# Rotary attention, snake convolutions, residual convolutions and four-direction selective scan on images

A Trainium2 kernel in Tile, and a series of changes to it. Each change is traced through the code, then its result is given.

The kernel keeps two images of 128 channels by 64 by 64 pixels in `g.xa` and applies four layers to them in place, up to the last direction of the last layer, whose result goes to `out`. The last layer, `layer3`, normalises each image into `xns[b]` in 8 blocks of 512 pixels, then runs a selective scan in four directions, 64 blocks in all. Per block, TensorE does the projections, ScalarE the `AF.Exp` of `expo` with `am` as its per-partition scale, VectorE the recurrence in `scan`, and GpSimd part of the products; `hl` carries the state from one block to the next. Tiles come from tagged pools with one to eight slots, and the framework derives the waits between engines from which instruction writes and which reads each tile. Inside `tc.manual_schedule()` the code interleaves the stages of several blocks, and `next_norm` normalises the second image while the first is scanned.

## The inputs

The reference program's inputs, by name, type and shape:

~~~text
x: float32 [2, 128, 64, 64]
L0_conv_gn_w: float32 [128]
L0_conv_gn_b: float32 [128]
L0_conv_w_qkv: float32 [384, 128]
L0_conv_b_qkv: float32 [384]
L0_conv_w_proj: float32 [128, 128]
L0_conv_b_proj: float32 [128]
L1_conv_cv1_w: float32 [64, 128, 3, 3]
L1_conv_cv1_g: float32 [64]
L1_conv_cv1_b: float32 [64]
L1_conv_conv0_w: float32 [128, 64, 9, 9]
L1_conv_conv0_g: float32 [128]
L1_conv_conv0_b: float32 [128]
L1_conv_offx_w: float32 [18, 64, 3, 3]
L1_conv_offx_b: float32 [18]
L1_conv_offx_g: float32 [18]
L1_conv_offx_beta: float32 [18]
L1_conv_dscx_w: float32 [128, 64, 9]
L1_conv_dscx_b: float32 [128]
L1_conv_gnx_g: float32 [128]
L1_conv_gnx_b: float32 [128]
L1_conv_offy_w: float32 [18, 64, 3, 3]
L1_conv_offy_b: float32 [18]
L1_conv_offy_g: float32 [18]
L1_conv_offy_beta: float32 [18]
L1_conv_dscy_w: float32 [128, 64, 9]
L1_conv_dscy_b: float32 [128]
L1_conv_gny_g: float32 [128]
L1_conv_gny_b: float32 [128]
L1_conv_fuse_w: float32 [128, 384, 1, 1]
L1_conv_fuse_g: float32 [128]
L1_conv_fuse_b: float32 [128]
L2_conv_w1: float32 [128, 128, 3, 3]
L2_conv_b1: float32 [128]
L2_conv_w2: float32 [128, 128, 3, 3]
L2_conv_b2: float32 [128]
L3_conv_ln_w: float32 [128]
L3_conv_ln_b: float32 [128]
L3_conv_W_in: float32 [512, 128]
L3_conv_conv_w: float32 [256, 1, 4]
L3_conv_conv_b: float32 [256]
L3_conv_W_xp: float32 [40, 256]
L3_conv_W_dt: float32 [256, 8]
L3_conv_b_dt: float32 [256]
L3_conv_A_log: float32 [256, 16]
L3_conv_Dp: float32 [256]
L3_conv_W_out: float32 [128, 256]
L3_conv_W_fuse: float32 [128, 512]
L3_conv_b_fuse: float32 [128]
~~~

## The kernel

This version passes the check below. Parts that the changes do not touch are left out, as marked.

~~~python
from contextlib import ExitStack
import numpy as np
import concourse.bass as bass
import concourse.tile as tile
from concourse import mybir
from concourse.masks import make_identity
from concourse._compat import with_exitstack
F32 = mybir.dt.float32
F16 = mybir.dt.float16
BF16 = mybir.dt.bfloat16
F32R = mybir.dt.float32r
I32 = mybir.dt.int32
AF = mybir.ActivationFunctionType
ALU = mybir.AluOpType
AX = mybir.AxisListType
PSUM = bass.MemoryType.PSUM
P = 128
NB = 2
HW = 64
L = HW * HW
BLK = 512
NBLK = L // BLK
RB = BLK // HW
NH = 4
CH = P // NH
K9 = 9
KC = K9 // 2
HP = HW + 2
H8 = HW + 2 * KC
N_STATE = 16
DTR = 8
VEC = [
# ... lines 33 to 39 left out
VI = {n: i for i, n in enumerate(VEC)}
class Ctx:
    pass
def interior(g, b, r0=0, rows=HW):
    return g.xa[:, b, 1 + r0 : 1 + r0 + rows, 1 : 1 + HW]
def columns(g, b, w0, n):
    return g.xa[:, b, 1 : 1 + HW, 1 + w0 : 1 + w0 + n].rearrange("p h w -> p w h")
def img(t):
    return t.rearrange("p (r w) -> p r w", w=HW)
def vec(g, name):
    i = VI[name]
    return g.vecs[:, i : i + 1]
def group_affine(g, sm, ps_tile, mv, grp, gamma, beta, eps, unbias):
    nc = g.nc
    nc.tensor.matmul(ps_tile[:, 0:1], grp, mv[:, 0:1], start=True, stop=True)
    mg = sm.tile([P, 1], F32, name="ga_mg")
    nc.vector.tensor_copy(mg, ps_tile[:, 0:1])
    dm = sm.tile([P, 1], F32, name="ga_dm")
    nc.vector.tensor_sub(dm, mv[:, 0:1], mg)
    vt = sm.tile([P, 1], F32, name="ga_vt")
    nc.vector.scalar_tensor_tensor(vt, dm, dm, mv[:, 1:2], ALU.mult, ALU.add)
    nc.tensor.matmul(ps_tile[:, 1:2], grp, vt, start=True, stop=True)
    sd = sm.tile([P, 1], F32, name="ga_sd")
    nc.scalar.activation(sd, ps_tile[:, 1:2], AF.Sqrt, bias=eps, scale=unbias)
    rs = sm.tile([P, 1], F32, name="ga_rs")
    nc.vector.reciprocal(rs, sd)
    sc = sm.tile([P, 1], F32, name="ga_sc")
    nc.vector.tensor_mul(sc, rs, gamma)
    tm = sm.tile([P, 1], F32, name="ga_tm")
    nc.vector.tensor_mul(tm, mg, sc)
    sh = sm.tile([P, 1], F32, name="ga_sh")
    nc.vector.tensor_sub(sh, beta, tm)
    return sc, sh
def flat(ap):
    return ap.rearrange("p r w -> p (r w)")
def layer0(g, I):
    nc, tc = g.nc, g.tc
    with ExitStack() as ctx:
        w = ctx.enter_context(tc.tile_pool(name="l0w", bufs=1))
        dr = ctx.enter_context(tc.tile_pool(name="l0dr", bufs=1, space=bass.MemoryType.DRAM))
        wv = w.tile([P, P], F32, name="wv")
        nc.scalar.dma_start(wv, I["wvT"])
        bv = w.tile([P, P], F32, name="bv")
        nc.scalar.dma_start(bv, I["bv"].partition_broadcast(P))
        wp3 = w.tile([96, NH, P], F32, name="wp3")
        nc.scalar.dma_start(wp3, I["wproj3"])
        flag = w.tile([1, 1], I32, name="flag")
        qd = [dr.tile([P, L], F32, name=f"qd{b}") for b in range(NB)]
        kd = [dr.tile([P, L], F32, name=f"kd{b}") for b in range(NB)]
        with ExitStack() as pctx:
            pw = pctx.enter_context(tc.tile_pool(name="l0pw", bufs=1))
            sm = pctx.enter_context(tc.tile_pool(name="l0psm", bufs=2))
            cp = pctx.enter_context(tc.tile_pool(name="l0cp", bufs=3))
            psq = pctx.enter_context(tc.tile_pool(name="l0psq", bufs=3, space=PSUM))
            psg = pctx.enter_context(tc.tile_pool(name="l0psg", bufs=2, space=PSUM))
            wqk = pw.tile([P, 4, P], F32, name="wqk")
            nc.scalar.dma_start(wqk, I["wqkT"])
            grp = pw.tile([P, P], F32, name="grp")
            nc.scalar.dma_start(grp, I["grp_mod"])
            hsel = pw.tile([P, NH], F32, name="hsel")
            nc.scalar.dma_start(hsel, I["hsel"])
            top = pw.tile([P, NB, 2, NBLK], F32, name="top")
            for b in range(NB):
                st = sm.tile([P, NBLK, 6], F32, name="st")
                for k in range(NBLK):
                    nc.vector.bn_stats(st[:, k, :], interior(g, b, k * RB, RB).rearrange("p r w -> p r w"))
                mv = sm.tile([P, 2], F32, name="mv")
                nc.vector.bn_aggr(mv, st.rearrange("p k s -> p (k s)"))
                pg = psg.tile([P, BLK], F32, name="pm")
# ... lines 109 to 113 left out
                for k in range(NBLK):
                    cols = slice(k * BLK, (k + 1) * BLK)
                    xv = interior(g, b, k * RB, RB)
                    cs = cp.tile([P, 2, BLK], F32, name="cs")
                    nc.sync.dma_start(cs, I["cossin"][:, :, cols])
                    for j, (n1, dst) in enumerate((("bq", qd[b]), ("bk", kd[b]))):
                        pq = psq.tile([P, 2, BLK], F32, name="pq")
                        for i in range(2):
                            nc.tensor.matmul(pq[:, i, :], wqk[:, 2 * j + i, :], xv, start=True, stop=True)
                        t1 = sm.tile([P, BLK], F32, name="rt1")
                        nc.vector.scalar_tensor_tensor(t1, pq[:, 0, :], vec(g, n1), cs[:, 0, :], ALU.add, ALU.mult)
                        t2 = sm.tile([P, BLK], F32, name="rt2")
                        nc.vector.scalar_tensor_tensor(t2, pq[:, 1, :], vec(g, n1 + "s"), cs[:, 1, :], ALU.add, ALU.mult)
                        t3 = cp.tile([P, BLK], F32, name="rt3")
# ... lines 128 to 130 left out
            t4 = pw.tile([P, NB, 2], F32, name="t4")
            nc.vector.tensor_reduce(t4, top, AX.X, ALU.max)
            nc.vector.tensor_mul(t4, t4, t4)
            pn = psg.tile([P, BLK], F32, name="pm")
# ... lines 135 to 138 left out
            hn = pw.tile([1, NB, 2, NH], F32, name="hn")
            nc.vector.tensor_copy(hn.rearrange("p b j h -> p (b j h)"), pn[0:1, : NB * 2 * NH])
            pr = pw.tile([1, NB, NH], F32, name="pr")
            nc.vector.tensor_mul(pr, hn[:, :, 0, :], hn[:, :, 1, :])
            ok = pw.tile([1, NB, NH], F32, name="ok")
            nc.vector.tensor_scalar(ok, pr, 81.0, None, ALU.is_lt)
            okm = pw.tile([1, 1], F32, name="okm")
# ... lines 146 to 152 left out
def project_v(g, b, wv, bv, v3, sm, ps_tile):
    nc = g.nc
    nc.gpsimd.memset(v3[:, :, :, 3 * CH :], 1.0)
    for k in range(NBLK):
        xf = sm.tile([P, BLK], F32, name="xf")
# ... lines 158 to 163 left out
        v32 = sm.tile([P, 4, NH, CH], F32, name="v32")
# ... lines 165 to 175 left out
def attend(g, wv, bv, wp3, qd, kd):
    nc, tc = g.nc, g.tc
    NS = L // P
    GR = 2
    with ExitStack() as ctx:
        kp = ctx.enter_context(tc.tile_pool(name="l0kp", bufs=2))
        qp = ctx.enter_context(tc.tile_pool(name="l0qp", bufs=2))
        vp = ctx.enter_context(tc.tile_pool(name="l0vp", bufs=2))
        sm = ctx.enter_context(tc.tile_pool(name="l0asm", bufs=2))
        ep = ctx.enter_context(tc.tile_pool(name="l0ep", bufs=8))
        pss = ctx.enter_context(tc.tile_pool(name="l0pss", bufs=3, space=PSUM))
        psa = ctx.enter_context(tc.tile_pool(name="l0psa", bufs=2, space=PSUM))
        k4, v3, q4 = {}, {}, {}
        def load_k(b):
            k4[b] = kp.tile([P, NH, NS // 4, P], F32, name="k4")
            for h in range(NH):
                src = kd[b][h * CH : (h + 1) * CH, :].rearrange("p (j r m) -> p j r m", r=4, m=P)
                for r in range(4):
                    nc.sync.dma_start(k4[b][r * CH : (r + 1) * CH, h], src[:, :, r, :])
        def load_q(b, h):
            q4[b, h] = qp.tile([P, L], F32, name="q4")
            for r in range(4):
                nc.sync.dma_start(q4[b, h][r * CH : (r + 1) * CH, :], qd[b][h * CH : (h + 1) * CH, :])
        def load_v(b):
            v3[b] = vp.tile([P, NS, NH, P], BF16, name="v3")
            project_v(g, b, wv, bv, v3[b], sm, lambda: pss.tile([P, GR, BLK], F32, name="ps")[:, 0, :])
        def scores(group):
            ps = pss.tile([P, GR, BLK], F32, name="ps")
            for i, (b, h, qb, kb) in enumerate(group):
                rows = slice((kb % 4) * CH, (kb % 4 + 1) * CH)
                nc.tensor.matmul(
                    ps[:, i, :], k4[b][rows, h, kb // 4, :], q4[b, h][rows, qb * BLK : (qb + 1) * BLK],
                    start=True, stop=True,
                )
            e = ep.tile([P, GR, BLK], F16, name="e16")
            n = len(group)
            nc.scalar.activation(e[:, :n, :], ps[:, :n, :], AF.Exp)
            return e
        acc = None
        def weigh(group, e):
            nonlocal acc
            for i, (b, h, qb, kb) in enumerate(group):
                if kb == 0:
                    acc = psa.tile([P, BLK], F32, name="acc")
                nc.tensor.matmul(acc, v3[b][:, kb, h, :], e[:, i, :], start=(kb == 0), stop=(kb == NS - 1))
                if kb == NS - 1:
                    done.append((b, h, qb, normalise(acc)))
        def normalise(acc):
            rec = sm.tile([96, BLK], F32, name="rec")
            nc.vector.reciprocal(rec[0:32], acc[96:128])
            nc.vector.tensor_copy(rec[32:64], rec[0:32])
            nc.vector.tensor_copy(rec[64:96], rec[0:32])
            an = sm.tile([96, BLK], F32, name="an")
            nc.vector.tensor_tensor(an, acc[0:96], rec, ALU.mult)
            return an
        def project(b, h, qb, an):
            pp = pss.tile([P, GR, BLK], F32, name="ps")
            nc.tensor.matmul(pp[:, 0, :], wp3[:, h, :], an, start=True, stop=True)
            xv = interior(g, b, qb * RB, RB)
            if h == 0:
                nc.vector.scalar_tensor_tensor(xv, img(pp[:, 0, :]), vec(g, "b_proj"), xv, ALU.add, ALU.add)
            else:
                nc.vector.tensor_add(xv, xv, img(pp[:, 0, :]))
# ... lines 239 to 267 left out
def attend_any(g, wv, bv, wp3, qd, kd):
    nc, tc = g.nc, g.tc
    NS = L // P
    with ExitStack() as ctx:
        big = ctx.enter_context(tc.tile_pool(name="l0big", bufs=1))
        sm = ctx.enter_context(tc.tile_pool(name="l0sm", bufs=2))
        at = ctx.enter_context(tc.tile_pool(name="l0at", bufs=2))
        pss = ctx.enter_context(tc.tile_pool(name="l0ps2", bufs=2, space=PSUM))
        pst = ctx.enter_context(tc.tile_pool(name="l0pst", bufs=2, space=PSUM))
        pso = ctx.enter_context(tc.tile_pool(name="l0pso", bufs=1, space=PSUM))
        id16 = big.tile([P, P], F16, name="id16")
        nc.vector.tensor_copy(id16, g.ident)
        for b in range(NB):
            qr = big.tile([P, L], F32, name="qr")
            kr = big.tile([P, L], F32, name="kr")
            nc.sync.dma_start(qr, qd[b])
            nc.sync.dma_start(kr, kd[b])
            v3 = big.tile([P, NS, NH, P], BF16, name="v3s")
            project_v(g, b, wv, bv, v3, sm, lambda: pss.tile([P, 2, BLK], F32, name="ps")[:, 0, :])
            def scores(qt, h):
                rows = slice(h * CH, (h + 1) * CH)
                s16 = at.tile([P, L], F16, name="s16")
                mx = sm.tile([P, 4], F32, name="mx")
                for j in range(4):
                    ps = pss.tile([P, 2, BLK], F32, name="ps")
# ... lines 293 to 306 left out
                nm16 = sm.tile([P, 1], F16, name="nm16")
                with nc.allow_low_precision("the reference's softmax is in float16"):
                    nc.vector.tensor_reduce(nm16, mx, AX.X, ALU.max, negate=True)
                nm = sm.tile([P, 1], F32, name="nm")
                nc.vector.tensor_scalar(nm, nm16, 8.0, None, ALU.add)
                e16 = at.tile([P, L], F16, name="e16s")
                return s16, nm, e16
            for qt in range(NS):
                aT = sm.tile([96, NH, P], F32, name="aT")
                for h in range(NH):
                    s16, nm, e16 = scores(qt, h)
                    nc.scalar.activation(e16, s16, AF.Exp, bias=nm)
                    pt = at.tile([P, NS, P], F16, name="pt")
                    for j in range(4):
                        pp = pst.tile([P, 8, P], F16, name="pp")
# ... lines 322 to 325 left out
                    po = pso.tile([P, P], F32, name="po")
                    for s in range(NS):
                        nc.tensor.matmul(po, v3[:, s, h, :], pt[:, s, :], start=(s == 0), stop=(s == NS - 1))
                    rec = sm.tile([96, P], F32, name="recs")
# ... lines 330 to 332 left out
                pp = pso.tile([P, P], F32, name="pm")
# ... lines 334 to 337 left out
def layer1(g, I):
    nc, tc = g.nc, g.tc
    with ExitStack() as ctx:
        big = ctx.enter_context(tc.tile_pool(name="l1big", bufs=1))
        sm = ctx.enter_context(tc.tile_pool(name="l1sm", bufs=2))
        hr = big.tile([P, H8, H8], F32, name="hr")
        fu = big.tile([P, NB, L], F32, name="fu")
        cum = big.tile([50, L], F32, name="cum")
        dsw = big.tile([P, 2, K9, P], F32, name="dsw")
        for b in range(NB):
            nc.scalar.dma_start(dsw[64 * b : 64 * b + 64], I["dscT"])
        grp = big.tile([P, P], F32, name="grp1")
        nc.scalar.dma_start(grp, I["grp_div"])
        fw = big.tile([P, 3, P], F32, name="fw")
        nc.scalar.dma_start(fw, I["fuseT"])
        with ExitStack() as actx:
            a = actx.enter_context(tc.tile_pool(name="l1a", bufs=1))
            ps = actx.enter_context(tc.tile_pool(name="l1ps", bufs=2, space=PSUM))
            cw = a.tile([P, 9, 64], F32, name="cw")
            nc.sync.dma_start(cw, I["cv1T"])
            w0 = a.tile([P, 81, P], F32, name="w0")
# ... lines 359 to 361 left out
            ow = a.tile([P, 9, 50], F32, name="ow")
            nc.scalar.dma_start(ow, I["offT"])
            ov = a.tile([50, 3], F32, name="ov")
            nc.scalar.dma_start(ov, I["offv"])
            cmat = a.tile([50, 50], F32, name="cmat")
            nc.scalar.dma_start(cmat, I["cum"])
            ob = a.tile([50, 1], F32, name="ob")
            nc.vector.scalar_tensor_tensor(ob, ov[:, 0:1], ov[:, 1:2], ov[:, 2:3], ALU.mult, ALU.add)
            hz = a.tile([P, H8, H8], F32, name="hz")
            nc.gpsimd.memset(hz, 0.0)
            for k in range(NBLK):
                r0 = k * RB
                pc = ps.tile([P, BLK], F32, name="pc")
# ... lines 375 to 394 left out
            for k in range(NBLK):
                r0 = k * RB
                pc = ps.tile([P, BLK], F32, name="pc")
# ... lines 398 to 404 left out
                th = sm.tile([50, BLK], F32, name="th")
                nc.scalar.activation(th, pc[:50, :], AF.Tanh, bias=ob, scale=ov[:, 0:1])
                pu = ps.tile([P, BLK], F32, name="pc")
                nc.tensor.matmul(pu[:50, :], cmat, th, start=True, stop=True)
                nc.vector.tensor_copy(cum[:, k * BLK : (k + 1) * BLK], pu[:50, :])
            for k in range(NBLK):
                r0 = k * RB
                acc = [ps.tile([P, BLK], F32, name=f"acc{b}") for b in range(NB)]
# ... lines 413 to 420 left out
                for b in range(NB):
                    o = sm.tile([P, BLK], F32, name="osil")
                    nc.scalar.activation(o, acc[b], AF.Silu, bias=vec(g, "conv0_b"), scale=vec(g, "conv0_g"))
                    pf = ps.tile([P, BLK], F32, name="pf")
                    nc.tensor.matmul(pf, fw[:, 0, :], o, start=True, stop=True)
                    nc.vector.tensor_copy(fu[:, b, k * BLK : (k + 1) * BLK], pf)
        with ExitStack() as bctx:
            bp = bctx.enter_context(tc.tile_pool(name="l1b", bufs=1))
            wk = bctx.enter_context(tc.tile_pool(name="l1wk", bufs=4))
            ps = bctx.enter_context(tc.tile_pool(name="l1ps2", bufs=2, space=PSUM))
            sel = bp.tile([50, K9, NB, 64], F32, name="sel")
# ... lines 432 to 438 left out
            dvec = bp.tile([P, K9], F32, name="dvec")
# ... lines 440 to 442 left out
            for di, nm in enumerate(("x", "y")):
                rows = slice(32 * di, 32 * di + 2 * K9)
                oraw = bp.tile([P, NB, L], F32, name="oraw")
                st = sm.tile([P, NB, NBLK, 6], F32, name="st1")
                for k in range(NBLK):
# ... lines 448 to 450 left out
                    for d in sorted(range(-KC, KC + 1), key=lambda d: -abs(d)):
                        hat = bp.tile([50, BLK], F32, name=f"hat{d + KC}")
# ... lines 453 to 455 left out
                    acc = [ps.tile([P, BLK], F32, name=f"acd{b}") for b in range(NB)]
                    order = sorted(range(K9), key=lambda t: -abs(t - KC))
                    for t in order:
                        kk = t - KC
                        feat = None
                        for d in range(-abs(kk), abs(kk) + 1):
# ... lines 462 to 466 left out
                            bc = ps.tile([P, BLK], F32, name="bc")
# ... lines 468 to 471 left out
                            if feat is None:
                                feat = wk.tile([P, RB, HW], F32, name="feat")
                                nc.vector.tensor_tensor(feat, img(bc), hv, ALU.mult)
                            else:
                                pd = wk.tile([P, RB, HW], F32, name="pd")
# ... lines 477 to 486 left out
                    for b in range(NB):
                        nc.scalar.activation(oraw[:, b, cols], acc[b], AF.Identity, bias=vec(g, f"dsc{nm}_b"))
                        nc.vector.bn_stats(st[:, b, k, :], oraw[:, b, cols])
                for b in range(NB):
                    mv = sm.tile([P, 2], F32, name="mv1")
                    nc.vector.bn_aggr(mv, st[:, b].rearrange("p k s -> p (k s)"))
                    pg = ps.tile([P, BLK], F32, name="pf")
                    sc, sh = group_affine(g, sm, pg, mv, grp, vec(g, f"gn{nm}_g"), vec(g, f"gn{nm}_b"), g.eps5, 1.0)
                    for k in range(NBLK):
                        cols = slice(k * BLK, (k + 1) * BLK)
                        o = sm.tile([P, BLK], F32, name="osil2")
                        nc.scalar.activation(o, oraw[:, b, cols], AF.Silu, bias=sh, scale=sc)
                        pf = ps.tile([P, BLK], F32, name="pf")
                        nc.tensor.matmul(pf, fw[:, 1 + di, :], o, start=True, stop=True)
                        nc.vector.tensor_add(fu[:, b, cols], fu[:, b, cols], pf)
            for b in range(NB):
                for k in range(2):
                    cols = slice(k * L // 2, (k + 1) * L // 2)
                    nc.scalar.activation(fu[:, b, cols], fu[:, b, cols], AF.Silu, bias=vec(g, "fuse_b"), scale=vec(g, "fuse_g"))
            for b in range(NB):
                st = sm.tile([P, NBLK, 6], F32, name="st2")
                for k in range(NBLK):
                    nc.vector.bn_stats(st[:, k, :], fu[:, b, k * BLK : (k + 1) * BLK])
                mv = sm.tile([P, 2], F32, name="mv2")
                nc.vector.bn_aggr(mv, st.rearrange("p k s -> p (k s)"))
                nmean = sm.tile([P, 1], F32, name="nmean")
                nc.vector.tensor_scalar(nmean, mv[:, 0:1], -1.0, None, ALU.mult)
                den = sm.tile([P, 1], F32, name="den")
                nc.vector.tensor_scalar(den, mv[:, 1:2], 4.0 * L / (L - 1.0), 4.0e-4, ALU.mult, ALU.add)
                inv = sm.tile([P, 1], F32, name="inv")
                nc.vector.reciprocal(inv, den)
                for k in range(NBLK // 2):
                    cols = slice(k * 2 * BLK, (k + 1) * 2 * BLK)
                    e = sm.tile([P, 2 * BLK], F32, name="gate")
                    nc.scalar.activation(e, fu[:, b, cols], AF.Square, bias=nmean)
                    nc.scalar.activation(e, e, AF.Sigmoid, bias=g.half, scale=inv)
                    nc.vector.tensor_mul(e, e, fu[:, b, cols])
                    xv = interior(g, b, k * 2 * RB, 2 * RB)
                    nc.gpsimd.tensor_add(xv, xv, img(e))
def layer2(g, I):
    nc, tc = g.nc, g.tc
    with ExitStack() as ctx:
        a = ctx.enter_context(tc.tile_pool(name="l2a", bufs=1))
        ps = ctx.enter_context(tc.tile_pool(name="l2ps", bufs=4, space=PSUM))
        ws = []
        for n in (1, 2):
            wt = a.tile([P, 9, P], F32, name=f"w{n}")
            nc.sync.dma_start(wt, I[f"w{n}T"])
            ws.append(wt)
        b23 = a.tile([P, 1], F32, name="b23")
        nc.vector.tensor_scalar(b23, vec(g, "b2"), 1.0 / 3.0, None, ALU.mult)
        ta = a.tile([P, NB, HP, HP], F32, name="ta")
        nc.gpsimd.memset(ta, 0.0)
        for step in range(3):
            for j, (src, wt) in enumerate(((g.xa, ws[0]), (ta, ws[1]))):
                for b in range(NB):
                    for k in range(NBLK):
                        r0 = k * RB
                        pc = ps.tile([P, BLK], F32, name="pc2")
                        for t in range(9):
                            dy, dx = divmod(t, 3)
                            nc.tensor.matmul(
                                pc, wt[:, t, :], src[:, b, r0 + dy : r0 + dy + RB, dx : dx + HW],
                                start=(t == 0), stop=(t == 8),
                            )
                        if j == 0:
                            nc.scalar.activation(
                                ta[:, b, 1 + r0 : 1 + r0 + RB, 1 : 1 + HW], img(pc), AF.Relu, bias=vec(g, "b1")
                            )
                        else:
                            xv = interior(g, b, r0, RB)
                            nc.vector.scalar_tensor_tensor(xv, img(pc), 1.0 / 3.0, xv, ALU.mult, ALU.add)
                            nc.scalar.activation(xv, xv, AF.Relu if step == 2 else AF.Identity, bias=b23)
def layer3(g, I, out):
    nc, tc = g.nc, g.tc
    NJ = 4
    NNG = N_STATE // NJ
    HB = 3
    with ExitStack() as ctx:
        a = ctx.enter_context(tc.tile_pool(name="l3a", bufs=1))
        dr = ctx.enter_context(tc.tile_pool(name="l3dr", bufs=2, space=bass.MemoryType.DRAM))
        psd = ctx.enter_context(tc.tile_pool(name="l3psd", bufs=3, space=PSUM))
        psb = ctx.enter_context(tc.tile_pool(name="l3psb", bufs=2, space=PSUM))
        psy = ctx.enter_context(tc.tile_pool(name="l3psy", bufs=1, space=PSUM))
        psm = ctx.enter_context(tc.tile_pool(name="l3psm", bufs=2, space=PSUM))
        winz = a.tile([P, 2, P], F32, name="winz")
        nc.sync.dma_start(winz, I["winzT"])
        wxp = a.tile([P, 2, 40], F32, name="wxp")
        nc.sync.dma_start(wxp, I["wxpT"])
        wdt = a.tile([40, 2, P], F32, name="wdt")
        nc.sync.dma_start(wdt[32:40], I["wdtT"])
        am = a.tile([P, 2, 4, NNG], F32, name="am")
        nc.sync.dma_start(am, I["alog4"])
        onesm = a.tile([P, P], F32, name="onesm")
        nc.vector.memset(onesm, 1.0 / P)
        mt = a.tile([P, 2, 4, P], F32, name="mt")
        wcs = a.tile([P, 2, 4, P], F32, name="wcs")
        with ExitStack() as sctx:
            st = sctx.enter_context(tc.tile_pool(name="l3st", bufs=1))
            wout = st.tile([P, 2, P], F32, name="wout")
            nc.sync.dma_start(wout, I["wout"])
            wfu = st.tile([P, 4, P], F32, name="wfu")
            nc.sync.dma_start(wfu, I["wfuseT"])
            for hf in range(2):
                pw = psb.tile([P, BLK], F32, name="pbc")
                nc.tensor.matmul(pw, wout[:, hf, :], wfu.rearrange("p d o -> p (d o)"), start=True, stop=True)
                nc.vector.tensor_copy(mt[:, hf].rearrange("p d o -> p (d o)"), pw)
            winx = st.tile([P, 2, P], F32, name="winx")
            nc.sync.dma_start(winx, I["winX"])
            for hf in range(2):
                pw = psb.tile([P, BLK], F32, name="pbc")
                for s in range(4):
                    ws = st.tile([P, P], F32, name="ws", bufs=2)
                    nc.vector.tensor_scalar(ws, winx[:, hf, :], vec(g, f"cw{hf}_{3 - s}"), None, ALU.mult)
                    nc.tensor.transpose(pw[:, s * P : (s + 1) * P], ws, g.ident)
                nc.vector.tensor_copy(wcs[:, hf].rearrange("p s o -> p (s o)"), pw)
        d4 = ctx.enter_context(tc.tile_pool(name="l3d4", bufs=2))
        wk = ctx.enter_context(tc.tile_pool(name="l3wk", bufs=4))
        up = ctx.enter_context(tc.tile_pool(name="l3u", bufs=2))
        ck = ctx.enter_context(tc.tile_pool(name="l3ck", bufs=2))
        sel = a.tile([4 * N_STATE, 2 * NNG, NJ, 32], F32R, name="sel")
# ... lines 608 to 612 left out
        fold = a.tile([P, 32], F32, name="fold")
        for j in range(NJ):
            nc.vector.tensor_copy(fold[32 * j : 32 * j + 32], g.ident[32 * j : 32 * j + 32, 32 * j : 32 * j + 32])
        hl = a.tile([P, 2, NNG, 4, 1], F32, name="hl")
        xns = [a.tile([P, HW + 2 * HB, HW], F32, name=f"xn{b}") for b in range(NB)]
        N = {}
        def ln_mean(b, k):
            N[k, "mean"] = psb.tile([P, BLK], F32, name="pbc")
            nc.tensor.matmul(N[k, "mean"], onesm, interior(g, b, k * RB, RB), start=True, stop=True)
        def ln_square(b, k):
            xc = N[k, "xc"] = ck.tile([P, BLK], F32, name="e")
            nc.vector.tensor_sub(img(xc), interior(g, b, k * RB, RB), img(N[k, "mean"]))
            N[k, "sq"] = ck.tile([P, BLK], F32, name="sq")
            nc.scalar.activation(N[k, "sq"], xc, AF.Square)
        def ln_var(b, k):
            N[k, "var"] = psb.tile([P, BLK], F32, name="pbc")
            nc.tensor.matmul(N[k, "var"], onesm, N[k, "sq"], start=True, stop=True)
        def ln_scale(b, k):
            nc.scalar.activation(N[k, "sq"], N[k, "var"], AF.Ln, bias=g.eps5)
            nc.scalar.activation(N[k, "sq"], N[k, "sq"], AF.Exp, scale=-0.5)
            nc.gpsimd.tensor_mul(N[k, "xc"], N[k, "xc"], N[k, "sq"])
        def ln_store(b, k):
            xn = xns[b]
            nc.scalar.activation(
                flat(xn[:, HB + k * RB : HB + (k + 1) * RB, :]), N[k, "xc"], AF.Identity, bias=vec(g, "ln_b"), scale=vec(g, "ln_w")
            )
        def columns_halo(b):
            xn = xns[b]
            top, bot = xn[:, 0:HB, :], xn[:, HB + HW :, :]
            nc.gpsimd.tensor_copy(top[:, :, 1:], xn[:, HW : HW + HB, : HW - 1])
            nc.gpsimd.memset(top[:, :, 0:1], 0.0)
            nc.gpsimd.tensor_copy(bot[:, :, : HW - 1], xn[:, HB : 2 * HB, 1:])
            nc.gpsimd.memset(bot[:, :, HW - 1 :], 0.0)
        def rows_halo(b):
            nc.gpsimd.memset(xns[b][:, HB - 1, HW - HB :], 0.0)
            nc.gpsimd.memset(xns[b][:, HB + HW, :HB], 0.0)
        dirs = ((2, True, False), (3, True, True), (0, False, False), (1, False, True))
        blocks = [
            (b, nd, c)
            for b in range(NB)
            for nd in range(4)
            for c in (range(NBLK - 1, -1, -1) if dirs[nd][2] else range(NBLK))
        ]
        NBK = len(blocks)
        S = {}
        def window(blk, shift):
            b, nd, c = blk
            xn = xns[b]
            if dirs[nd][1]:
                r0 = HB - shift
                return xn[:, r0 : r0 + HW, c * RB : (c + 1) * RB].rearrange("p h w -> p w h")
            f0 = HB * HW + c * BLK - shift
            return flat(xn)[:, f0 : f0 + BLK]
        def shaped(blk, t):
            return img(t) if dirs[blk[1]][1] else t
        def conv(i, hf):
            blk = blocks[i]
            sgn = -1 if dirs[blk[1]][2] else 1
            pu = S[i]["pu", hf] = psm.tile([P, BLK], F32, name="pm3")
            for s in range(4):
                nc.tensor.matmul(shaped(blk, pu), wcs[:, hf, s, :], window(blk, sgn * s), start=(s == 0), stop=(s == 3))
        def conv_silu(i):
            u = S[i]["u"] = up.tile([P, 2, BLK], F32, name="u")
            for hf in range(2):
                nc.scalar.activation(u[:, hf, :], S[i].pop(("pu", hf)), AF.Silu, bias=vec(g, f"cb_{hf}"))
            nc.scalar.preload_act_table_set("natural_log_exp_and_others")
        def zproj(i):
            S[i]["pz"] = []
            for hf in range(2):
                pz = psm.tile([P, BLK], F32, name="pm3")
                nc.tensor.matmul(shaped(blocks[i], pz), winz[:, hf, :], window(blocks[i], 0), start=True, stop=True)
                S[i]["pz"].append(pz)
        def zproj_silu(i):
            z = S[i]["z"] = up.tile([P, 2, BLK], F32, name="z", bufs=1)
            for hf, pz in enumerate(S[i].pop("pz")):
                nc.scalar.activation(z[:, hf, :], pz, AF.Silu)
            nc.scalar.preload_act_table_set("natural_log_exp_and_others")
        def xproj(i):
            S[i]["px"] = px = psm.tile([P, BLK], F32, name="pm3")
            for hf in range(2):
                nc.tensor.matmul(px[:40, :], wxp[:, hf, :], S[i]["u"][:, hf, :], start=(hf == 0), stop=(hf == 1))
        def xproj_copy(i):
            px = S[i].pop("px")
            S[i]["xd"] = ck.tile([40, BLK], F32, name="xd", bufs=1)
            nc.scalar.copy(S[i]["xd"][32:40], px[32:40, :])
            bc = S[i]["bc"] = ck.tile([4 * N_STATE, BLK], F32R, name="bc")
            nc.scalar.copy(bc[0:32], px[0:32, :])
            nc.vector.tensor_sub(bc[32:64], px[0:32, :], bc[0:32].bitcast(F32))
        def delta(i):
            S[i]["pdt"] = []
            for hf in range(2):
                pdt = psm.tile([P, BLK], F32, name="pm3")
                nc.tensor.matmul(pdt, wdt[32:40, hf, :], S[i]["xd"][32:40], start=True, stop=True)
                S[i]["pdt"].append(pdt)
        def softplus(i, hf):
            pdt = S[i]["pdt"][hf]
            dd = ck.tile([P, 2, BLK], F32, name="dd")
            e = ck.tile([P, BLK], F32, name="e")
            nc.scalar.activation(e, pdt, AF.Abs, bias=vec(g, f"bdt_{hf}"))
            nc.scalar.activation(dd[:, 0, :], pdt, AF.Relu, bias=vec(g, f"bdt_{hf}"))
            nc.scalar.activation(e, e, AF.Exp, scale=-1.0)
            nc.scalar.activation(e, e, AF.Ln, bias=g.one)
            S[i]["dd", hf] = dd, e
        def spread(i, hf):
            s_ = S[i]
            dd, e = s_.pop(("dd", hf))
            nc.gpsimd.tensor_add(dd[:, 0, :], dd[:, 0, :], e)
            nc.gpsimd.tensor_mul(dd[:, 1, :], dd[:, 0, :], s_["u"][:, hf, :])
            dx = dr.tile([P, 2, BLK], F32, name="dx")
            nc.sync.dma_start(dx, dd)
            dd4 = d4.tile([P, 2, 4, BLK], F32, name="dd4")
# ... lines 724 to 728 left out
        def weights(k):
            i, hf, ng = groups[k]
            s_ = S[i]
            pb = psb.tile([P, BLK], F32, name="pbc")
            nc.tensor.matmul(pb, sel[:, ng].rearrange("p j c -> p (j c)"), s_["bc"], start=True, stop=True)
            if hf == 0:
                pc = psb.tile([P, BLK], F32, name="pbc")
                nc.tensor.matmul(pc, sel[:, NNG + ng].rearrange("p j c -> p (j c)"), s_["bc"], start=True, stop=True)
                s_["pb", ng], s_["pc", ng] = pb, pc
            G[k] = {"pb": pb, "db": wk.tile([P, 4, BLK], F32, name="db")}
        def copies(k, n):
            i, hf, ng = groups[k]
            if hf == 0:
                t = ck.tile([P, BLK], F32, name=f"{n}4_{ng}", bufs=1)
                nc.scalar.copy(t, S[i].pop(("p" + n, ng)))
                S[i][n, ng] = t
        def db_dve(k):
            i, hf, ng = groups[k]
            x, n = G[k], 3
            nc.vector.tensor_tensor(
                x["db"][:, :n, :], x["pb"].unsqueeze(1).to_broadcast([P, n, BLK]), S[i]["d4", hf][:, 1, :n, :], ALU.mult
            )
        def db_pool(k):
            i, hf, ng = groups[k]
            x, n = G[k], 3
            nc.gpsimd.tensor_tensor(
                x["db"][:, n:, :], S[i]["b", ng].unsqueeze(1).to_broadcast([P, 4 - n, BLK]), S[i]["d4", hf][:, 1, n:, :], ALU.mult
            )
        def expo(k, q):
            i, hf, ng = groups[k]
            da = psd.tile([P, BLK], F32, name="da")
            nc.scalar.activation(da, S[i]["d4", hf][:, 0, q, :], AF.Exp, scale=am[:, hf, q, ng : ng + 1])
            G[k]["da", q] = da
        def scan(k, q):
            i, hf, ng = groups[k]
            d0, d1 = G[k].pop(("da", q)), G[k]["db"][:, q, :]
            if dirs[blocks[i][1]][2]:
                d0, d1 = d0[:, ::-1], d1[:, ::-1]
            first = i % NBLK == 0
            nc.vector.tensor_tensor_scan(d1, d0, d1, 0.0 if first else hl[:, hf, ng, q, :], ALU.mult, ALU.add)
        def keep(k):
            i, hf, ng = groups[k]
            last = 0 if dirs[blocks[i][1]][2] else BLK - 1
            nc.scalar.copy(hl[:, hf, ng], G[k]["db"][:, :, last : last + 1])
        def cmul(k):
            i, hf, ng = groups[k]
            for h in range(2):
                v = G[k]["db"][:, 2 * h : 2 * h + 2, :]
                nc.gpsimd.tensor_mul(v, v, S[i]["c", ng].unsqueeze(1).to_broadcast([P, 2, BLK]))
        def sums(k):
            i, hf, ng = groups[k]
            if ng == 0:
                S[i]["y", hf] = psy.tile([P, BLK], F32, name="py")
            for q in range(4):
                nc.tensor.matmul(
                    S[i]["y", hf][32 * q : 32 * q + 32, :], fold, G[k]["db"][:, q, :],
                    start=(ng == 0), stop=(ng == NNG - 1),
                )
            del G[k]
        def gate(i, hf):
            s_ = S[i]
            gt = s_["gt", hf] = ck.tile([P, BLK], F32, name="gt")
            nc.vector.scalar_tensor_tensor(
                gt, s_["u"][:, hf, :], vec(g, f"dp_{hf}"), s_.pop(("y", hf)), ALU.mult, ALU.add
            )
        def gate_z(i, hf):
            gt = S[i]["gt", hf]
            nc.gpsimd.tensor_mul(gt, gt, S[i]["z"][:, hf, :])
        def finish(i):
            b, nd, c = blocks[i]
            s_ = S.pop(i)
            pf = psm.tile([P, BLK], F32, name="pm3")
            for hf in range(2):
                nc.tensor.matmul(pf, mt[:, hf, dirs[nd][0], :], s_["gt", hf], start=(hf == 0), stop=(hf == 1))
            xv = columns(g, b, c * RB, RB) if dirs[nd][1] else interior(g, b, c * RB, RB)
            if nd == 0:
                nc.vector.scalar_tensor_tensor(xv, img(pf), vec(g, "b_fuse"), xv, ALU.add, ALU.add)
            elif nd < 3:
                nc.vector.tensor_add(xv, xv, img(pf))
            else:
                res = ck.tile([P, BLK], F32, name="res", bufs=1)
                nc.vector.tensor_add(img(res), xv, img(pf))
                nc.sync.dma_start(out[b, :, c * BLK : (c + 1) * BLK], res)
        groups = [(i, hf, ng) for i in range(NBK) for hf in range(2) for ng in range(NNG)]
        G = {}
        def begin(i):
            if i < NBK:
                S[i] = {}
                if i % (4 * NBLK) == 0:
                    columns_halo(blocks[i][0])
                if i % (4 * NBLK) == 2 * NBLK:
                    rows_halo(blocks[i][0])
                conv(i, 0)
        def front(i, slot):
            if i < NBK:
                if slot == 0:
                    conv(i, 1)
                elif slot == 1:
                    conv_silu(i)
                    xproj(i)
                elif slot == 2:
                    xproj_copy(i)
                    delta(i)
                elif slot == 3:
                    softplus(i, 0)
                elif slot == 4:
                    spread(i, 0)
                    softplus(i, 1)
                elif slot == 5:
                    spread(i, 1)
            if 0 < i <= NBK and slot == 5:
                zproj(i - 1)
            if 0 < i <= NBK and slot == 6:
                zproj_silu(i - 1)
            if slot == 7:
                begin(i + 1)
        LN = {4: ln_mean, 5: ln_square, 6: ln_var, 7: ln_scale, 8: ln_store}
        def next_norm(i, slot):
            for j, s in ((i, slot), (i - 1, slot + 8)):
                b, k = divmod(j, 4 * NBLK)
                k -= 4 * NBLK - 2 - NBLK
                if j >= 0 and b + 1 < NB and 0 <= k < NBLK and s in LN:
                    LN[s](b + 1, k)
        with tc.manual_schedule():
            tc.keep_in_program_order(nc.scalar.preload_act_table_set("natural_log_exp_and_others"))
            nc.scalar.activation(am, am, AF.Exp)
            nc.vector.tensor_scalar(am, am, -1.0, None, ALU.mult)
            for t in range(NBLK + 1):
                for s in LN:
                    if 0 <= t - s // 7 < NBLK:
                        LN[s](0, t - s // 7)
# ... lines 860 to 868 left out
            AHEAD = 2
# ... lines 870 to 907 left out
def body(ctx, tc, I, out, layers=(0, 1, 2, 3), dump=None):
# ... lines 909 to 911 left out
    keep = ctx.enter_context(tc.tile_pool(name="keep", bufs=1))
    g.xa = keep.tile([P, NB, HP, HP], F32, name="xa")
    for b in range(NB):
        nc.sync.dma_start(interior(g, b), I["x"][b].rearrange("c (h w) -> c h w", w=HW))
    for e in (0, HP - 1):
        nc.gpsimd.memset(g.xa[:, :, e, :], 0.0)
        nc.gpsimd.memset(g.xa[:, :, 1 : HP - 1, e], 0.0)
    g.vecs = keep.tile([P, len(VEC)], F32, name="vecs")
    nc.scalar.dma_start(g.vecs, I["vecs"])
    g.ident = keep.tile([P, P], F32, name="ident")
    make_identity(nc, g.ident)
    cst = keep.tile([P, 4], F32, name="cst")
    for i, v in enumerate((1e-6, 1e-5, 1.0, 0.5)):
        nc.vector.memset(cst[:, i : i + 1], v)
    g.eps6, g.eps5, g.one, g.half = (cst[:, i : i + 1] for i in range(4))
    if 0 in layers:
        layer0(g, I)
# ... lines 929 to 934 left out
    else:
        for b in range(NB):
            nc.sync.dma_start(out[b].rearrange("c (h w) -> c h w", w=HW), interior(g, b))
def _constants():
    dh = P // 2
    inv_freq = 1.0 / 10000.0 ** (np.arange(0, dh, 2, dtype=np.float32) / dh)
    f = np.arange(HW, dtype=np.float32)[:, None] * inv_freq[None, :]
    fh = np.broadcast_to(f[:, None, :], (HW, HW, P // 4))
    fw = np.broadcast_to(f[None, :, :], (HW, HW, P // 4))
    freqs = np.concatenate([fh, fw], axis=-1).reshape(L, dh)
    scale = 1.0 / np.sqrt(np.sqrt(CH))
    sign = np.tile(np.array([-1.0, 1.0], np.float32), P // 2)[:, None]
    cossin = scale * np.stack(
        [np.repeat(np.cos(freqs), 2, axis=1).T, sign * np.repeat(np.sin(freqs), 2, axis=1).T], axis=1
    )
# ... lines 950 to 1012 left out
def kernel(**inputs):
# ... lines 1014 to 1017 left out
    for name, a in _arrays(inputs).items():
        arrays[f"in_{name}"] = a
        aps[name] = nc.dram_tensor(f"in_{name}", a.shape, mybir.dt.from_np(a.dtype), kind="ExternalInput").ap()
    out = nc.dram_tensor("out_0", (NB, P, L), F32, kind="ExternalOutput").ap()
# ... lines 1022 to 1026 left out
~~~

## The check

Each version is built for the chip and then run in the instruction-level simulator with its race detector on. The run must end, and the outputs must be finite and agree with the reference within bounds. A version can fail by a data race (a PSUM bank conflict among them), a semaphore race, a deadlock, NaN or inf, wrong values, a read of memory that it has not written, or a refusal by the build. The simulator fills memory that was never written with NaN and refuses most reads of bytes that still belong to an earlier tile. Tile gives a tile its slot at its first write; tiles of one tag take their slots in the order in which the code first writes them, while other ready work may be reordered; a deadlock over slots is found when the kernel is built.

## Change 1, to the kernel above

~~~diff
--- before.py
+++ after.py
@@ -850,13 +850,10 @@
                 if j >= 0 and b + 1 < NB and 0 <= k < NBLK and s in LN:
                     LN[s](b + 1, k)
         with tc.manual_schedule():
-            tc.keep_in_program_order(nc.scalar.preload_act_table_set("natural_log_exp_and_others"))
-            nc.scalar.activation(am, am, AF.Exp)
-            nc.vector.tensor_scalar(am, am, -1.0, None, ALU.mult)
-            for t in range(NBLK + 1):
-                for s in LN:
-                    if 0 <= t - s // 7 < NBLK:
-                        LN[s](0, t - s // 7)
+            nc.scalar.preload_act_table_set("natural_log_exp_and_others")
+            for k in range(NBLK):
+                for s in LN.values():
+                    s(0, k)
             begin(0)
             for slot in range(8):
                 front(0, slot)
~~~

The change removes the `AF.Exp` and negation of `am`, unwraps the table preload, and runs the first image's normalisation block by block instead of skewed. Two things are to be checked: whether each block's `e`, `sq` and `pbc` tiles get slots and release them in the new order, and whether `am` holds minus the exponential of `alog4` when `expo` reads it.

`LN.values()` yields `ln_mean`, `ln_square`, `ln_var`, `ln_scale`, `ln_store`, so block k runs all five before block k+1. A block takes two `pbc` tiles from the 2 slots of `psb`: the mean is last read in `ln_square`, the variance in `ln_scale`. It takes one `e` and one `sq` from 2 slots each, last read in `ln_store` and `ln_scale`. Each last reader precedes the next block's first write, so no circle over slots arises and the first place holds.

The only writer of `am` left is `nc.sync.dma_start(am, I["alog4"])`. `expo` computes `da` = exp(delta · a) with the raw logarithm a, where exp(-delta · exp(a)) was meant. delta is a softplus and positive, so every entry a above 0, a decay rate above 1, gives `da` above 1.

`scan` writes h = `da` · h + `db` over `G[k]["db"]`, and `hl` carries h through 8 blocks, 4096 steps. The growth is exp(a · sum of delta); float32 ends near exp(88.7). With a = ln 16 a mean delta of 0.008 suffices, and `db` overflows to infinity.

Verdict: it produces NaN or inf.

Result: the version produced NaN or inf.

~~~text
NonfiniteError: db_43791 has 24 nonfinite elements, 4.6875%
~~~

## Change 2, to the kernel above

~~~diff
--- before.py
+++ after.py
@@ -577,6 +577,8 @@
         nc.sync.dma_start(wdt[32:40], I["wdtT"])
         am = a.tile([P, 2, 4, NNG], F32, name="am")
         nc.sync.dma_start(am, I["alog4"])
+        nc.scalar.activation(am, am, AF.Exp)
+        nc.vector.tensor_scalar(am, am, -1.0, None, ALU.mult)
         onesm = a.tile([P, P], F32, name="onesm")
         nc.vector.memset(onesm, 1.0 / P)
         mt = a.tile([P, 2, 4, P], F32, name="mt")
@@ -617,24 +619,24 @@
         xns = [a.tile([P, HW + 2 * HB, HW], F32, name=f"xn{b}") for b in range(NB)]
         N = {}
         def ln_mean(b, k):
-            N[k, "mean"] = psb.tile([P, BLK], F32, name="pbc")
-            nc.tensor.matmul(N[k, "mean"], onesm, interior(g, b, k * RB, RB), start=True, stop=True)
+            N["mean"] = psb.tile([P, BLK], F32, name="pbc")
+            nc.tensor.matmul(N["mean"], onesm, interior(g, b, k * RB, RB), start=True, stop=True)
         def ln_square(b, k):
-            xc = N[k, "xc"] = ck.tile([P, BLK], F32, name="e")
-            nc.vector.tensor_sub(img(xc), interior(g, b, k * RB, RB), img(N[k, "mean"]))
-            N[k, "sq"] = ck.tile([P, BLK], F32, name="sq")
-            nc.scalar.activation(N[k, "sq"], xc, AF.Square)
+            xc = N["xc"] = ck.tile([P, BLK], F32, name="xc", bufs=1)
+            nc.vector.tensor_sub(img(xc), interior(g, b, k * RB, RB), img(N["mean"]))
+            N["sq"] = ck.tile([P, BLK], F32, name="sq", bufs=1)
+            nc.scalar.activation(N["sq"], xc, AF.Square)
         def ln_var(b, k):
-            N[k, "var"] = psb.tile([P, BLK], F32, name="pbc")
-            nc.tensor.matmul(N[k, "var"], onesm, N[k, "sq"], start=True, stop=True)
+            N["var"] = psb.tile([P, BLK], F32, name="pbc")
+            nc.tensor.matmul(N["var"], onesm, N["sq"], start=True, stop=True)
         def ln_scale(b, k):
-            nc.scalar.activation(N[k, "sq"], N[k, "var"], AF.Ln, bias=g.eps5)
-            nc.scalar.activation(N[k, "sq"], N[k, "sq"], AF.Exp, scale=-0.5)
-            nc.gpsimd.tensor_mul(N[k, "xc"], N[k, "xc"], N[k, "sq"])
+            nc.scalar.activation(N["sq"], N["var"], AF.Ln, bias=g.eps5)
+            nc.scalar.activation(N["sq"], N["sq"], AF.Exp, scale=-0.5)
+            nc.gpsimd.tensor_mul(N["xc"], N["xc"], N["sq"])
         def ln_store(b, k):
             xn = xns[b]
             nc.scalar.activation(
-                flat(xn[:, HB + k * RB : HB + (k + 1) * RB, :]), N[k, "xc"], AF.Identity, bias=vec(g, "ln_b"), scale=vec(g, "ln_w")
+                flat(xn[:, HB + k * RB : HB + (k + 1) * RB, :]), N["xc"], AF.Identity, bias=vec(g, "ln_b"), scale=vec(g, "ln_w")
             )
         def columns_halo(b):
             xn = xns[b]
@@ -850,7 +852,7 @@
                 if j >= 0 and b + 1 < NB and 0 <= k < NBLK and s in LN:
                     LN[s](b + 1, k)
         with tc.manual_schedule():
-            tc.keep_in_program_order(nc.scalar.preload_act_table_set("natural_log_exp_and_others"))
+            nc.scalar.preload_act_table_set("natural_log_exp_and_others")
             nc.scalar.activation(am, am, AF.Exp)
             nc.vector.tensor_scalar(am, am, -1.0, None, ALU.mult)
             for t in range(NBLK + 1):
~~~

The change adds an early `AF.Exp` and negation of `am`, drops `k` from the keys of `N`, gives `xc` and `sq` one buffer each, and unwraps the table preload. Two things are to be checked: whether `N["xc"]` and `N["sq"]` belong to block `k` whenever `ln_scale` and `ln_store` run, and whether `am` is exponentiated and negated exactly once before `expo`.

In the loop over `t`, `s // 7` is 0 for stages 4 to 6 and 1 for 7 and 8. Trip t thus runs mean, square and variance of block t, then `ln_scale` and `ln_store` of block t-1. With `k` gone from the keys, `ln_square` has already replaced `N["xc"]` and `N["sq"]` by block t's. Blocks 0 to 6 of `xns[0]` receive the data of blocks 1 to 7, and trip 8 scales block 7 a second time. The first place fails for image 0. In `next_norm`, stage 8 of block i-1 falls at slot 0 and block i starts at slot 4, so image 1 is normalised correctly.

`am` is loaded once. The added pair leaves -exp(a), and the pair kept in `tc.manual_schedule()` turns this into -exp(-exp(a)): -1.1e-7 in place of -16 for a = ln 16. This stands ahead of the normalisation loop and reaches every `expo` of both images.

States that should decay are then summed over up to 4096 positions, so `out` is far off in image 1 too, where the shifted blocks play no part.

Verdict: it gives wrong values.

Result: the version gave wrong values.

~~~text
output 0 (2, 128, 64, 64): relative error 1.236e+01 (under 2e-2 is asked for); farthest at (1, 5, 20, 15): -339.9097900390625 for -0.260745108127594
~~~

## Change 3, to the kernel above

~~~diff
--- before.py
+++ after.py
@@ -577,6 +577,8 @@
         nc.sync.dma_start(wdt[32:40], I["wdtT"])
         am = a.tile([P, 2, 4, NNG], F32, name="am")
         nc.sync.dma_start(am, I["alog4"])
+        nc.scalar.activation(am, am, AF.Exp)
+        nc.vector.tensor_scalar(am, am, -1.0, None, ALU.mult)
         onesm = a.tile([P, P], F32, name="onesm")
         nc.vector.memset(onesm, 1.0 / P)
         mt = a.tile([P, 2, 4, P], F32, name="mt")
@@ -617,24 +619,24 @@
         xns = [a.tile([P, HW + 2 * HB, HW], F32, name=f"xn{b}") for b in range(NB)]
         N = {}
         def ln_mean(b, k):
-            N[k, "mean"] = psb.tile([P, BLK], F32, name="pbc")
-            nc.tensor.matmul(N[k, "mean"], onesm, interior(g, b, k * RB, RB), start=True, stop=True)
+            N["mean"] = psb.tile([P, BLK], F32, name="pbc")
+            nc.tensor.matmul(N["mean"], onesm, interior(g, b, k * RB, RB), start=True, stop=True)
         def ln_square(b, k):
-            xc = N[k, "xc"] = ck.tile([P, BLK], F32, name="e")
-            nc.vector.tensor_sub(img(xc), interior(g, b, k * RB, RB), img(N[k, "mean"]))
-            N[k, "sq"] = ck.tile([P, BLK], F32, name="sq")
-            nc.scalar.activation(N[k, "sq"], xc, AF.Square)
+            xc = N["xc"] = ck.tile([P, BLK], F32, name="xc", bufs=1)
+            nc.vector.tensor_sub(img(xc), interior(g, b, k * RB, RB), img(N["mean"]))
+            N["sq"] = ck.tile([P, BLK], F32, name="sq", bufs=1)
+            nc.scalar.activation(N["sq"], xc, AF.Square)
         def ln_var(b, k):
-            N[k, "var"] = psb.tile([P, BLK], F32, name="pbc")
-            nc.tensor.matmul(N[k, "var"], onesm, N[k, "sq"], start=True, stop=True)
+            N["var"] = psb.tile([P, BLK], F32, name="pbc")
+            nc.tensor.matmul(N["var"], onesm, N["sq"], start=True, stop=True)
         def ln_scale(b, k):
-            nc.scalar.activation(N[k, "sq"], N[k, "var"], AF.Ln, bias=g.eps5)
-            nc.scalar.activation(N[k, "sq"], N[k, "sq"], AF.Exp, scale=-0.5)
-            nc.gpsimd.tensor_mul(N[k, "xc"], N[k, "xc"], N[k, "sq"])
+            nc.scalar.activation(N["sq"], N["var"], AF.Ln, bias=g.eps5)
+            nc.scalar.activation(N["sq"], N["sq"], AF.Exp, scale=-0.5)
+            nc.gpsimd.tensor_mul(N["xc"], N["xc"], N["sq"])
         def ln_store(b, k):
             xn = xns[b]
             nc.scalar.activation(
-                flat(xn[:, HB + k * RB : HB + (k + 1) * RB, :]), N[k, "xc"], AF.Identity, bias=vec(g, "ln_b"), scale=vec(g, "ln_w")
+                flat(xn[:, HB + k * RB : HB + (k + 1) * RB, :]), N["xc"], AF.Identity, bias=vec(g, "ln_b"), scale=vec(g, "ln_w")
             )
         def columns_halo(b):
             xn = xns[b]
@@ -850,13 +852,10 @@
                 if j >= 0 and b + 1 < NB and 0 <= k < NBLK and s in LN:
                     LN[s](b + 1, k)
         with tc.manual_schedule():
-            tc.keep_in_program_order(nc.scalar.preload_act_table_set("natural_log_exp_and_others"))
-            nc.scalar.activation(am, am, AF.Exp)
-            nc.vector.tensor_scalar(am, am, -1.0, None, ALU.mult)
-            for t in range(NBLK + 1):
-                for s in LN:
-                    if 0 <= t - s // 7 < NBLK:
-                        LN[s](0, t - s // 7)
+            nc.scalar.preload_act_table_set("natural_log_exp_and_others")
+            for k in range(NBLK):
+                for s in LN.values():
+                    s(0, k)
             begin(0)
             for slot in range(8):
                 front(0, slot)
~~~

The change moves the `AF.Exp` and negation of `am` to its load, drops `k` from the keys of `N`, gives `xc` and `sq` one buffer, unwraps the preload, and normalises the first image block by block. Two things are to be checked: whether `am` holds its final value when `expo` reads it, and whether `next_norm` finishes each block with `N` before the next block overwrites its entries.

`am` is filled by `nc.sync.dma_start(am, I["alog4"])`, then `AF.Exp` and the product with -1.0 rewrite it in place; the pair inside `tc.manual_schedule()` is gone. Each instruction reads the tile that its predecessor writes, so the framework orders DMA, ScalarE, VectorE and finally `expo`. One exponential and one negation leave -exp(a), as `expo` needs.

For the first image the loop runs all five stages of block k before block k+1, so each lookup in `N` finds block k's tile. For the second, `next_norm` runs stages 4 to 7 at slots 4 to 7 of trip i, and stage 8 at slot 0 of trip i+1; the next `ln_mean` comes at slot 4 and the next `ln_square` at slot 5. `N["xc"]` and `N["sq"]` are replaced only after `ln_store`.

One slot each is enough for the same reason: the last reader stands before the next first write. `xc` no longer shares the two `e` slots with `softplus`, and its new slot has the size of the one that `sq` gives up, so the pool does not grow. The unwrapped preload writes no tile, so no operand of any stage depends on where it lands. The tables are right as well: the Trainium skill, "ScalarE: Activation LUTs", says that a compiler pass puts a load before every activation that needs one, which covers the moved `AF.Exp` too.

Verdict: it passes the check.

Result: the version passed the check.
